# A change to a kernel

A Trainium2 kernel in raw Bass. Each change is traced through the code before it is run; then its result is given, and at the end why.

## The inputs

From the reference program:

~~~python
kernel_name = 'mk_adaln_d2_jaxref_r8_c1f089'
~~~

The reference program's inputs, by name, type and shape:

~~~text
L0_attn_x: float32 [4, 1024, 128]
L0_attn_Wq: float32 [128, 128]
L0_attn_Wk: float32 [128, 128]
L0_attn_Wv: float32 [128, 128]
L0_attn_Wo: float32 [128, 128]
L0_attn_bo: float32 [128]
L0_attn_rel_emb: float32 [32, 16]
L0_ffn_Wg: float32 [8, 128]
L0_ffn_W1: float32 [8, 256, 128]
L0_ffn_b1: float32 [8, 256]
L0_ffn_A1: float32 [8, 16, 128]
L0_ffn_B1: float32 [8, 256, 16]
L0_ffn_W2: float32 [8, 128, 256]
L0_ffn_b2: float32 [8, 128]
L0_ffn_A2: float32 [8, 16, 256]
L0_ffn_B2: float32 [8, 128, 16]
L0_ffn_W3: float32 [8, 256, 128]
L0_ffn_b3: float32 [8, 256]
L0_ffn_A3: float32 [8, 16, 128]
L0_ffn_B3: float32 [8, 256, 16]
L0_c: float32 [4, 128]
L0_wmod: float32 [128, 768]
L1_attn_Wq: float32 [128, 1024]
L1_attn_Wk: float32 [128, 1024]
L1_attn_Wv: float32 [128, 1024]
L1_attn_Wr: float32 [1024, 128]
L1_ffn_wqkv: float32 [2, 128, 1536]
L1_ffn_q_scale: float32 [2, 64]
L1_ffn_k_scale: float32 [2, 64]
L1_ffn_wo: float32 [2, 512, 128]
L1_ffn_ln_g: float32 [2, 128]
L1_ffn_ln_b: float32 [2, 128]
L1_ffn_w1: float32 [2, 128, 682]
L1_ffn_b1: float32 [2, 682]
L1_ffn_w2: float32 [2, 341, 128]
L1_ffn_b2: float32 [2, 128]
L1_c: float32 [4, 128]
L1_wmod: float32 [128, 768]
~~~

## The kernel

This version passes the check below. Parts that the changes do not touch are left out, as marked.

~~~python
import math
from contextlib import ExitStack
import numpy as np
import concourse.bass as bass
from concourse import mybir
F32 = mybir.dt.float32
F32R = mybir.dt.float32r
BF16 = mybir.dt.bfloat16
U32 = mybir.dt.uint32
ALU = mybir.AluOpType
ACT = mybir.ActivationFunctionType
AX = mybir.AxisListType.X
ds = bass.ds
P = 128
BATCH, SEQ, DIM = 4, 1024, 128
TOKENS = BATCH * SEQ
TILES = TOKENS // P
TB = SEQ // P
BANK = 512
HEADS = 16
PAIRS = BATCH * HEADS // 2
# ... lines 22 to 59 left out
def allocate(nc, ctx, g):
# ... lines 61 to 65 left out
    g.mod_cols = sb("mod_cols", [P, 2, 6, BATCH])
    g.gate_rows = sb("gate_rows", [P, 2, 2, BATCH, DIM])
# ... lines 68 to 74 left out
def setup(nc, g):
    stage_sems = []
    with ExitStack() as ctx:
# ... lines 78 to 82 left out
        cT = sb("cT", [P, 2, BATCH])
        silu_c = sb("silu_c", [P, 2, BATCH])
        silu_wide = sb("silu_wide", [P, 2, BATCH, P])
        wmod = sb("wmod", [P, 2, 6 * DIM])
        gabs = sb("gabs", [P, 2 * BATCH * DIM])
        gsgn = sb("gsgn", [P, 2 * BATCH * DIM])
        raw = sb("raw", [P, 2 * BATCH * DIM])
# ... lines 90 to 100 left out
        with nc.Block() as block:
            @block.sync
            def _(sp):
# ... lines 104 to 110 left out
                for b in range(BATCH):
# ... lines 112 to 129 left out
            def _(pe):
# ... lines 131 to 134 left out
                for l in range(2):
                    for j in range(6):
                        col = (l * 6 + j) * BATCH
                        mm = pe.matmul(g.ps[:, 0, col:col + BATCH], wmod[:, l, j * DIM:(j + 1) * DIM],
# ... lines 139 to 141 left out
                for l in range(2):
                    for n, j in enumerate((2, 5)):
                        for b in range(BATCH):
# ... lines 145 to 154 left out
            def _(dve):
                dve.wait_ge(silu_done, 1)
                dve.tensor_copy(silu_wide[:], silu_c[:].unsqueeze(3).to_broadcast([P, 2, BATCH, P])).then_inc(wide, 1)
# ... lines 158 to 180 left out
                dve.tensor_tensor(g.ga_bo[:], g.gate_rows[:, 0, 0], bo_row[:].unsqueeze(1).to_broadcast([P, BATCH, DIM]),
                                  ALU.mult).then_inc(step, 1)
def norm_modulate(nc, g, layer, which, add_ga_bo=False, shift=False):
    tag = f"n{layer}{which}_"
    stage_sems = []
    with ExitStack() as ctx:
# ... lines 187 to 198 left out
        with nc.Block() as block:
            @block.vector
            def _(dve):
                with dve.Fori(0, BATCH) as b:
# ... lines 203 to 225 left out
            def _(act):
                with act.Fori(0, BATCH) as b:
# ... lines 228 to 238 left out
            def _(pe):
                pe.sem_inc(turned, 1)
                pe.sem_inc(evacuated, 1)
                with pe.Fori(0, BATCH) as b:
# ... lines 243 to 363 left out
def at(it, jj, f):
    if isinstance(it, int):
# ... lines 366 to 368 left out
def wait(eng, sem, it, jj, f):
    v = at(it, jj, f)
    if not isinstance(v, int) or v > 0:
# ... lines 372 to 375 left out
    last = plan.JOBS // 4 - 1
# ... lines 377 to 383 left out
def batch_of(it, jj):
    return (4 * it + jj) // 16 if isinstance(it, int) else (it * 4 + jj) // 16
def attention(nc, g, layer):
# ... lines 387 to 393 left out
    with ExitStack() as ctx:
# ... lines 395 to 439 left out
        if layer == 0:
            stack_in = [sem(f"stack_in{n}") for n in range(2)]
            v_done = sem("v_done")
            table_done = sem("table_done")
        else:
# ... lines 445 to 448 left out
            v_done = sem("v_done")
# ... lines 450 to 453 left out
        with nc.Block() as block:
            @block.sync
            def _(sp):
# ... lines 457 to 478 left out
                else:
                    def pair(it, n):
                        if not (isinstance(it, int) and 2 * it + n == 0):
# ... lines 482 to 499 left out
            def _(pool):
# ... lines 501 to 515 left out
                def pair(it, n):
                    b = it // 4
                    if layer == 0:
                        head = (it % 4) * 4 + 2 * n
                        wait(pool, product_done, it, 2 * n, lambda J: plan.step(J - 2))
                        pool.tensor_copy(v[n][:, :, :, 0:8], g.v_all[:, ds(b * TB, TB), ds(head * 8, 16)].rearrange(
                            "p t (h d) -> p t h d", h=2)).then_inc(v_done, 1)
# ... lines 523 to 526 left out
                    else:
                        pool.wait_ge(weights_in, (it * 2 + n) * 112 + 112)
                        if not (isinstance(it, int) and 2 * it + n == 0):
# ... lines 530 to 533 left out
                    if not (isinstance(it, int) and it == 0):
# ... lines 535 to 545 left out
            def _(pe):
# ... lines 547 to 580 left out
                def turn(it, jj, J):
                    n = J // 2 % 2
                    for s in range(8):
# ... lines 584 to 610 left out
                        if job is not None and 0 <= job < JOBS:
                            lag = J - job
                            if kt == 0:
                                wait(pe, out_done, it, jj, lambda J2: J2 - lag)
                                wait(pe, v_done, it, jj, lambda J2: ((J2 - lag) // 2 + 1) * (1 if layer == 0 else 2))
# ... lines 616 to 628 left out
            def _(dve):
# ... lines 630 to 651 left out
                def turn(it, jj, J):
                    for s in range(8):
# ... lines 654 to 684 left out
                        if s == 1 and 0 <= J - 1 < JOBS:
# ... lines 686 to 688 left out
                            if not (isinstance(it, int) and J - 2 < 0):
# ... lines 690 to 694 left out
                        for key in plan.items(J, s):
# ... lines 696 to 698 left out
                            if key[0] == "y":
                                lag = J - key[1]
                                wait(dve, item_done, it, jj, lambda J2: plan.index["y", J2 - lag, 0] + 1)
                                if isinstance(it, int):
# ... lines 703 to 724 left out
            def _(act):
                def copy_v(it, jj, J, key):
                    _, p, n = key
                    t0 = 4 * (n - 8)
                    act.activation(v[p % 2][:, t0:t0 + 4].rearrange("p t h d -> p t (h d)"),
                                   shared.rearrange("p (t c) -> p t c", t=4), ACT.Copy).then_inc(v_done, 1)
                    if J is None:
                        act.wait_ge(v_done, n - 7)
                    else:
                        wait(act, v_done, it, jj, lambda J2: 2 * (J2 // 2 + 1) + n - 7)
# ... lines 735 to 984 left out
def local_attention(nc, g, layer):
    stage_sems = []
    with ExitStack() as ctx:
# ... lines 988 to 1018 left out
        square_done, v_done = sem("square_done"), sem("v_done")
        sum_done = sem("sum_done")
        floor_done = sem("floor_done")
        inv_done = sem("inv_done")
        rotate_done = sem("rotate_done")
        pool_step = sem("pool_step")
        rotated_done = sem("rotated_done")
        front_done = sem("front_done")
        q_out, k_out = sem("q_out"), sem("k_out")
        proj_done = sem("proj_done")
        z_done = sem("z_done")
        scores_done = sem("scores_done")
        min_done = sem("min_done")
        probs_done = sem("probs_done")
        inv_sum_done = sem("inv_sum_done")
        scaled_done = sem("scaled_done")
        turn_done = sem("turn_done")
        turned5, turned6 = sem("turned5"), sem("turned6")
        product_done = sem("product_done")
        out_done = sem("out_done")
        loaded, ready, tables, held = sem("loaded"), sem("ready"), sem("tables"), sem("held")
        held_dve = sem("held_dve")
        heads_of = lambda ap: ap.rearrange("p (h d) -> p h d", d=LDH)
        flat = lambda ap: ap.rearrange("p j t -> p (j t)")
        def reach(eng, sem, count):
            if not isinstance(count, int) or count > 0:
                eng.wait_ge(sem, count)
        def batches(eng, turn):
            for t in range(TB):
                turn(0, t)
            with eng.Fori(1, BATCH) as b:
                for t in range(TB):
                    turn(b, t)
        def exists(b, t, n):
            return not isinstance(b, int) or t - n >= 0
        with nc.Block() as block:
            @block.sync
            def _(sp):
                for dst, src in ((w[:], g.wqkv[layer]), (wo[:], g.wo[layer]), (rot[:], g.rotary), (mask[:], g.band)):
                    sp.dma_start(dst, src).then_inc(loaded, 16)
                for n, src in enumerate((g.q_scale, g.k_scale)):
                    sp.dma_start(scale_rows[:, n, :], src[layer].partition_broadcast(P)).then_inc(loaded, 16)
            @block.gpsimd
            def _(pool):
                def take(b, t):
                    pool.tensor_copy(h_tile[t % 2][:], g.zA[:, ds(b, 1), ds(t * P, P)].rearrange("p a t -> p (a t)"))\
                        .then_inc(h_done, 1)
                def front(n):
                    reach(pool, floor_done, n + 1)
                    settle(pool, held)
                    reach(pool, rotated_done, n)
                    settle(pool, held)
                    pool.tensor_tensor(inv_norm[:], squared_norm[:], minus_half[:], ALU.pow).then_inc(inv_done, 1)
                    reach(pool, rotate_done, n + 1)
                    settle(pool, held)
                    reach(pool, front_done, n)
                    settle(pool, held)
                    pool.tensor_tensor(rotated[:], by_cos[:], by_sin[:], ALU.add).then_inc(pool_step, 1)
                def over_norm(n):
                    reach(pool, pool_step, n + 1)
                    settle(pool, held)
                    reach(pool, inv_done, n + 1)
                    settle(pool, held)
                    pool.tensor_tensor(rotated[:], rotated[:], inv_norm[:].unsqueeze(2).to_broadcast([P, 16, LDH]),
                                       ALU.mult).then_inc(rotated_done, 1)
                def scale(k, s):
                    reach(pool, inv_sum_done, k + 1)
                    settle(pool, held)
                    pool.tensor_tensor(probs[s][:, :, P - LWIN:], probs[s][:, :, P - LWIN:],
                                       inv_sum[:, s, :].unsqueeze(2).to_broadcast([P, G, KEYS]), ALU.mult)\
                        .then_inc(scaled_done, 1)
                take(0, 0)
                take(0, 1)
                pool.memset(minus_half[:], -0.5)
                for t in probs + [k_ring] + q_T[0] + q_T[1]:
                    pool.memset(t[:], 0.0)
                pool.memset(v_ring[:, 0, :], 0.0).then_inc(ready, 1)
                pool.wait_ge(ready, 1)
                front(0)
                over_norm(0)
                pool.wait_ge(qkv_done, 1)
                take(0, 2)
# ... lines 1101 to 1108 stand in the diff
                    scale(2 * T + 1, 1)
                batches(pool, turn)
            @block.tensor
            def _(pe):
                def qkv(n, t):
                    reach(pe, h_done, n + 1)
                    reach(pe, rotate_done, n)
                    reach(pe, square_done, 2 * n)
# ... lines 1117 to 1123 stand in the diff
                    reach(pe, probs_done, k)
                    for j in range(G):
                        h = s * G + j
# ... lines 1127 to 1135 stand in the diff
                        for own in range(2):
                            col = j % 2 * 2 * P + own * P
                            mm = pe.transpose(g.ps[:, 5 + j // 2, col:col + P], probs[s][:, j, own * P:(own + 1) * P], g.ident[:])
                    mm.then_inc(turn_done, 1)
                def product(k, t, s):
                    reach(pe, turned5, k + 1)
                    reach(pe, turned6, k + 1)
                    reach(pe, out_done, k)
                    for pair in range(2):
                        for own in range(2):
                            for odd in range(2):
                                h = s * G + 2 * pair + odd
                                col = odd * 2 * P + own * P
                                mm = pe.matmul(g.ps[64 * odd:64 * odd + 64, 7, h // 2 * P:(h // 2 + 1) * P],
                                               v_ring[:, t + own, h * LDH:(h + 1) * LDH], probs_T[s][:, pair, col:col + P],
                                               start=(own == 0), stop=(own == 1), tile_position=(0, 64 * odd))
# ... lines 1152 to 1165 stand in the diff
                                              rotated[:, 8 * a + 2 * j:8 * a + 2 * j + 2, :].rearrange("p h d -> p (h d)"),
                                              g.ident[:])
# ... lines 1168 to 1185 stand in the diff
                        reach(pe, q_out, T + 1)
                        reach(pe, k_out, T + 1)
                    scores(2 * T + s, t, s)
                pe.wait_ge(loaded, 96)
                pe.wait_ge(ready, 1)
                qkv(0, 0)
                front_turn(0)
                qkv(1, 1)
# ... lines 1194 to 1201 stand in the diff
                pe.wait_ge(z_done, last)
                project(last)
            @block.scalar
            def _(act):
                def square(n):
                    reach(act, qkv_done, n + 1)
                    reach(act, sum_done, n)
                    for a in range(2):
                        act.activation(squares[:, a * INNER:(a + 1) * INNER], g.ps[:, a, :], ACT.Square).then_inc(square_done, 1)
                def take_v(n, t):
                    reach(act, qkv_done, n + 1)
                    act.activation(v_ring[:, t % TB + 1, :], g.ps[:, 2, :], ACT.Copy).then_inc(v_done, 1)
                def exps(k, s):
                    reach(act, min_done, k + 1)
                    reach(act, turn_done, k - 1)
                    reach(act, inv_sum_done, k - 1)
                    for j in range(G):
                        done = act.activation(probs[s][:, j, P - LWIN:], g.ps[:, 3 + j // 2, j % 2 * KEYS:(j % 2 + 1) * KEYS],
                                              ACT.Exp, bias=row_min[:, s, j:j + 1], scale=-1.0,
                                              accum_out=row_sum[:, s, j:j + 1])
                    done.then_inc(probs_done, 1)
                def evacuate(k, s):
                    reach(act, turn_done, k + 1)
                    reach(act, product_done, k - 1)
                    act.activation(probs_T[s][:, 1, :], g.ps[:, 6, :], ACT.Copy).then_inc(turned6, 1)
                def take_out(k, s):
                    reach(act, product_done, k + 1)
                    act.activation(flat(out_T[:, 2 * s:2 * s + 2, :]), g.ps[:, 7, 2 * s * P:2 * (s + 1) * P], ACT.Copy)\
                       .then_inc(out_done, 1)
                def take_k(n, t):
                    reach(act, front_done, n + 1)
                    t = t % TB + 1
                    act.activation(k_ring[:, :, t * P:(t + 1) * P], g.ps[:, 6, :].rearrange("p (j t) -> p j t", j=4), ACT.Copy)\
# ... lines 1235 to 1251 stand in the diff
                take_k(0, 0)
                square(1)
                take_v(1, 1)
                batches(act, turn)
                last = BATCH * TB - 1
                evacuate(2 * last + 1, 1)
                take_out(2 * last, 0)
                take_out(2 * last + 1, 1)
            @block.vector
            def _(dve):
                def rotate(n, t, a):
                    reach(dve, square_done, 2 * n + 1 + a)
                    if a == 0:
                        reach(dve, pool_step, n)
                    wide = [P, 8, LDH]
                    qk = heads_of(g.ps[:, a, :])
                    dve.tensor_tensor(by_cos[:, 8 * a:8 * a + 8, :], qk, rot[:, t % TB, a, 0, :].unsqueeze(1).to_broadcast(wide), ALU.mult)
                    for h in range(2):
                        d, o = slice(32 * h, 32 * h + 32), slice(32 - 32 * h, 64 - 32 * h)
                        last = dve.tensor_tensor(by_sin[:, 8 * a:8 * a + 8, d], qk[:, :, o],
                                                 rot[:, t % TB, a, 1, d].unsqueeze(1).to_broadcast([P, 8, 32]), ALU.mult)
                    if a == 1:
                        last.then_inc(rotate_done, 1)
                def sum_squares(n):
                    reach(dve, square_done, 2 * n + 2)
                    reach(dve, inv_done, n)
                    dve.tensor_reduce(squared_norm[:], heads_of(squares[:]), AX, ALU.add).then_inc(sum_done, 1)
                def floor_norm(n):
                    reach(dve, sum_done, n + 1)
                    dve.tensor_scalar(squared_norm[:], squared_norm[:], 1e-24, None, ALU.max).then_inc(floor_done, 1)
                def mins(k, t, s):
                    reach(dve, scores_done, k + 1)
                    settle(dve, held_dve)
                    for j in range(G):
                        sc = g.ps[:, 3 + j // 2, j % 2 * KEYS:(j % 2 + 1) * KEYS]
                        last = dve.tensor_tensor_reduce(out=sc, in0=sc, in1=mask[:, min(t, 1), :], scale=1.0, scalar=3e38,
                                                        op0=ALU.add, op1=ALU.min, accum_out=row_min[:, s, j:j + 1])
                    last.then_inc(min_done, 1)
                def invert_sum(k, s):
                    reach(dve, probs_done, k + 1)
                    reach(dve, scaled_done, k - 1)
                    dve.reciprocal(inv_sum[:, s, :], row_sum[:, s, :]).then_inc(inv_sum_done, 1)
                def evacuate(k, s):
                    reach(dve, turn_done, k + 1)
                    reach(dve, product_done, k - 1)
                    dve.tensor_copy(probs_T[s][:, 0, :], g.ps[:, 5, :]).then_inc(turned5, 1)
                def take_q(n, t):
                    reach(dve, front_done, n + 1)
                    for odd, rows in enumerate((TOP, LOW)):
                        last = dve.tensor_copy(flat(q_T[t % 2][odd][rows]), g.ps[rows, 5, :])
                    last.then_inc(q_out, 1)
                def add(n, b, t):
                    reach(dve, proj_done, n + 1)
                    for rows in (TOP, LOW):
                        last = dve.tensor_tensor(shifted(g.zB, rows, b, t * P, P), shifted(g.zA, rows, b, t * P, P),
                                                 g.ps[rows, 2, 0:P], ALU.add)
                    last.then_inc(z_done, 1)
# ... lines 1309 to 1327 stand in the diff
                    sc = scale_rows[:, a, :]
                    for h in range(2):
                        d, o = slice(32 * h, 32 * h + 32), slice(32 - 32 * h, 64 - 32 * h)
                        last = dve.tensor_tensor(rot[:, :, a, 1, d], rot[:, :, a, 1, d], sc[:, o].unsqueeze(1).to_broadcast([P, TB, 32]), ALU.mult)
                    last = dve.tensor_tensor(rot[:, :, a, 0, :], rot[:, :, a, 0, :], sc.unsqueeze(1).to_broadcast([P, TB, LDH]), ALU.mult)
                last.then_inc(tables, 1)
                dve.wait_ge(tables, 1)
                dve.tensor_scalar(rot[:, :, 0], rot[:, :, 0], -8.0, None, ALU.mult).then_inc(tables, 1)
                dve.wait_ge(tables, 2)
                rotate(0, 0, 0)
                rotate(0, 0, 1)
                sum_squares(0)
                floor_norm(0)
                take_q(0, 0)
                rotate(1, 1, 0)
                rotate(1, 1, 1)
                sum_squares(1)
                floor_norm(1)
                batches(dve, turn)
                last = BATCH * TB - 1
                add(last - 1, BATCH - 1, TB - 2)
                evacuate(2 * last + 1, 1)
                add(last, BATCH - 1, TB - 1)
def mlp(nc, g, layer):
    stage_sems = []
    with ExitStack() as ctx:
        ctx.callback(give_back, nc, stage_sems)
        def sb(name, shape, dt=F32):
            return ctx.enter_context(nc.sbuf_tensor(f"m{layer}_{name}", shape, dt))
        def sem(name):
            return kept(nc, stage_sems, f"m{layer}_{name}")
        CHUNKS = TOKENS // BANK
        SIZES = (P, P, LHID - 2 * P)
        w1 = sb("w1", [P, 2 * LHID])
        w1_scaled = sb("w1_scaled", [P, 2 * LHID])
        w2 = sb("w2", [P, 3, DIM])
        b1 = sb("b1", [P, 2, 3])
        cols = sb("cols", [P, 3])
        mean_of = sb("mean_of", [P, P])
        centred = sb("centred", [P, BANK])
        squares = sb("squares", [P, BANK])
        variance = sb("variance", [P, BANK])
        std = sb("std", [P, BANK])
        rstd = sb("rstd", [P, BANK])
        normed = [sb(f"normed{n}", [P, BANK]) for n in range(2)]
        gelu = [sb(f"gelu{n}", [P, BANK]) for n in range(2)]
        hidden = [sb(f"hidden{n}", [P, BANK]) for n in range(3)]
        loaded, ready, shift_mm, folded = sem("loaded"), sem("ready"), sem("shift_mm"), sem("folded")
        mean_done, centred_done, square_done, var_done, eps_done, std_done, rstd_done, normed_done = map(sem, (
            "mean_done", "centred_done", "square_done", "var_done", "eps_done", "std_done", "rstd_done", "normed_done"))
        up_done, gelu_done, hidden_done, down_done, z_done, held = map(sem, (
            "up_done", "gelu_done", "hidden_done", "down_done", "z_done", "held"))
        def unit_cols(k, j):
            start = k * LHID + j * P
            return slice(start, start + SIZES[j])
        def z_shifted(z, c):
            return z[:, ds(c // 2, 1), ds((c % 2) * BANK, BANK)].rearrange("p a t -> p (a t)")
        with nc.Block() as block:
            @block.sync
            def _(sp):
                for dst, src in ((w1[:], g.mw1[layer]), (w2[:], g.mw2[layer]), (b1[:], g.mb1[layer]), (cols[:], g.mcols[layer])):
                    sp.dma_start(dst, src).then_inc(loaded, 16)
            @block.gpsimd
            def _(pool):
                pool.memset(mean_of[:], 1.0 / DIM).then_inc(ready, 1)
            @block.tensor
            def _(pe):
                def mean(n, c):
                    pe.wait_ge(centred_done, n + 1)
                    pe.matmul(g.ps[:, 0, :], mean_of[:], z_shifted(g.zB, c), start=True, stop=True).then_inc(mean_done, 1)
                def var(n):
                    pe.wait_ge(square_done, n + 1)
                    pe.wait_ge(eps_done, n + 1)
                    pe.matmul(g.ps[:, 1, :], mean_of[:], squares[:], start=True, stop=True).then_inc(var_done, 1)
                def up(c, u, j):
                    i = 3 * u + j
                    pe.wait_ge(normed_done, c + 1)
                    pe.wait_ge(hidden_done, c * 3 + j + 1)
                    for k in range(2):
                        mm = pe.matmul(g.ps[0:SIZES[j], 2 + 2 * k + i % 2, :], w1_scaled[:, unit_cols(k, j)], normed[u][:],
                                       start=True, stop=True)
                    mm.then_inc(up_done, 1)
                def down(c, u, j):
                    pe.wait_ge(hidden_done, c * 3 + j + 3)
                    if j == 0:
                        pe.wait_ge(z_done, c + 1)
# ... lines 1414 to 1438 left out
            def _(act):
                def square(n):
                    act.wait_ge(centred_done, n + 2)
                    if not isinstance(n, int):
                        act.wait_ge(var_done, n)
                    act.activation(squares[:], centred[:], ACT.Square).then_inc(square_done, 1)
# ... lines 1445 to 1453 left out
                square(0)
                root(0)
                with act.Fori(0, CHUNKS // 2) as cc:
                    for u in range(2):
                        c = cc * 2 + u
                        gate(c, u, 0)
                        square(c + 1)
# ... lines 1461 to 1464 left out
            def _(dve):
                dve.sem_inc(eps_done, 1)
                dve.sem_inc(hidden_done, 2)
                dve.sem_inc(z_done, 2)
# ... lines 1469 to 1495 left out
                def add(c, u):
# ... lines 1497 to 1501 left out
                    last.then_inc(z_done, 1)
# ... lines 1503 to 1557 left out
def program(nc, g, stages=("l0a", "l0f", "l1a", "l1f")):
    with ExitStack() as ctx:
# ... lines 1560 to 1564 left out
        with ExitStack() as first:
            g.toeplitz_all = first.enter_context(nc.sbuf_tensor("toeplitz_all", [P, HEADS, 2 * P], F32))
            g.ga_bo = first.enter_context(nc.sbuf_tensor("ga_bo", [P, BATCH, DIM], F32))
# ... lines 1568 to 1579 left out
        if "l1f" in stages:
            g.zA = ctx.enter_context(nc.sbuf_tensor("zA", [P, BATCH, SEQ + 1], F32))
            g.zB = ctx.enter_context(nc.sbuf_tensor("zB", [P, BATCH, SEQ + 1], F32))
# ... lines 1583 to 1590 left out
def store(nc, g):
    stored = nc.alloc_semaphore("stored")
    with nc.Block() as block:
        @block.sync
        def _(sp):
            for b in range(BATCH):
                sp.dma_start(g.out[b], g.x[:, b * TB:(b + 1) * TB, :]).then_inc(stored, 16)
            sp.wait_ge(stored, 16 * BATCH)
def lay_out(inputs):
    f = {k: np.ascontiguousarray(v) for k, v in inputs.items()}
    a = {}
    a["x_in"] = f["L0_attn_x"].reshape(BATCH, TB, P, DIM).transpose(0, 2, 1, 3)
# ... lines 1603 to 1644 left out
_OUT = (BATCH, P, TB, DIM)
def kernel(**inputs):
# ... lines 1647 to 1661 left out
    return _np.ascontiguousarray(got.reshape(_OUT).transpose(0, 2, 1, 3).reshape(BATCH, SEQ, DIM))
~~~

## The check

Each version is built for the chip and then run in the instruction-level simulator with its race detector on. The run must end, and the outputs must be finite and agree with the reference within bounds. A version can fail by a data race, a semaphore race, a deadlock, NaN or inf, wrong values, a read of memory that it has not written, or a refusal by the build. The simulator fills memory that was never written with NaN and refuses most reads of bytes that still belong to an earlier tile.

## Change 1, to the kernel above

~~~diff
--- before.py
+++ after.py
@@ -1101,8 +1101,8 @@
                 def turn(b, t):
                     T = b * TB + t
                     front(T + 1)
+                    over_norm(T + 1)
                     scale(2 * T, 0)
-                    over_norm(T + 1)
                     reach(pool, qkv_done, T + 2)
                     ahead = t + 3
                     take(b if ahead < TB else (b + 1) % BATCH, ahead % TB)
@@ -1117,7 +1117,7 @@
                     for a in range(3):
                         if a == 2:
                             reach(pe, v_done, n)
-                            reach(pe, z_done, n - 3)
+                            reach(pe, z_done, n - 4)
                         mm = pe.matmul(g.ps[:, a, :], h_tile[t % 2][:], w[:, a * INNER:(a + 1) * INNER], start=True, stop=True)
                     mm.then_inc(qkv_done, 1)
                 def scores(k, t, s):
@@ -1127,9 +1127,12 @@
                         mm = pe.matmul(g.ps[:, 3 + j // 2, j % 2 * KEYS:(j % 2 + 1) * KEYS], q_T[t % 2][h % 2][:, h // 2, :],
                                        k_ring[:, h // 2, t * P + P - LWIN:(t + 2) * P], start=True, stop=True)
                     mm.then_inc(scores_done, 1)
-                def turn_probs(k, s):
+                def turn_probs(k, s, fronts=None):
                     reach(pe, scaled_done, k + 1)
                     if s == 0:
+                        reach(pe, q_out, fronts)
+                        reach(pe, k_out, fronts)
+                    else:
                         reach(pe, turned5, k)
                         reach(pe, turned6, k)
                     for j in range(G):
@@ -1152,14 +1155,14 @@
                     mm.then_inc(product_done, 1)
                 def project(n):
                     reach(pe, out_done, 2 * n + 2)
-                    reach(pe, v_done, n + 4 if not isinstance(n, int) else min(n + 4, BATCH * TB + 2))
+                    reach(pe, v_done, n + 5 if not isinstance(n, int) else min(n + 5, BATCH * TB + 2))
                     for j in range(4):
                         mm = pe.matmul(g.ps[:, 2, 0:P], wo[:, j, :], out_T[:, j, :], start=(j == 0), stop=(j == 3))
                     mm.then_inc(proj_done, 1)
                 def front_turn(n):
                     reach(pe, rotated_done, n + 1)
-                    reach(pe, turned5, 2 * n - 1)
-                    reach(pe, turned6, 2 * n - 1)
+                    reach(pe, turned5, 2 * n - 2)
+                    reach(pe, turned6, 2 * n - 2)
                     for a in range(2):
                         for j in range(4):
                             mm = pe.transpose(g.ps[:, 5 + a, j * P:(j + 1) * P],
@@ -1168,18 +1171,19 @@
                     mm.then_inc(front_done, 1)
                 def turn(b, t):
                     T = b * TB + t
+                    qkv(T + 2, t + 2)
                     scores_at(b, t, 0)
+                    if exists(b, t, 1):
+                        turn_probs(2 * T - 1, 1)
                     if exists(b, t, 2):
                         project(T - 2)
                     if exists(b, t, 1):
-                        turn_probs(2 * T - 1, 1)
                         product(2 * T - 2, (t - 1) % TB, 0)
-                    qkv(T + 2, t + 2)
                     scores_at(b, t, 1)
-                    turn_probs(2 * T, 0)
+                    front_turn(T + 1)
                     if exists(b, t, 1):
                         product(2 * T - 1, (t - 1) % TB, 1)
-                    front_turn(T + 1)
+                    turn_probs(2 * T, 0, fronts=T + 2)
                 def scores_at(b, t, s):
                     T = b * TB + t
                     if s == 0:
@@ -1194,8 +1198,6 @@
                 batches(pe, turn)
                 last = BATCH * TB - 1
                 project(last - 1)
-                pe.wait_ge(q_out, last + 2)
-                pe.wait_ge(k_out, last + 2)
                 turn_probs(2 * last + 1, 1)
                 product(2 * last, TB - 1, 0)
                 product(2 * last + 1, TB - 1, 1)
@@ -1235,17 +1237,17 @@
                        .then_inc(k_out, 1)
                 def turn(b, t):
                     T = b * TB + t
+                    square(T + 2)
+                    take_v(T + 2, t + 2)
                     exps(2 * T, 0)
                     if exists(b, t, 1):
                         evacuate(2 * T - 1, 1)
                         take_out(2 * T - 2, 0)
-                    square(T + 2)
+                    take_k(T + 1, t + 1)
                     exps(2 * T + 1, 1)
-                    take_v(T + 2, t + 2)
-                    evacuate(2 * T, 0)
-                    take_k(T + 1, t + 1)
                     if exists(b, t, 1):
                         take_out(2 * T - 1, 1)
+                    evacuate(2 * T, 0)
                 act.wait_ge(ready, 1)
                 square(0)
                 take_v(0, 0)
@@ -1309,19 +1311,19 @@
                 def turn(b, t):
                     T = b * TB + t
                     mins(2 * T, t, 0)
+                    if exists(b, t, 1):
+                        evacuate(2 * T - 1, 1)
+                    rotate(T + 2, t + 2, 0)
                     if exists(b, t, 2):
                         add(T - 2, b if t >= 2 else b - 1, (t - 2) % TB)
-                    if exists(b, t, 1):
-                        evacuate(2 * T - 1, 1)
                     invert_sum(2 * T, 0)
-                    rotate(T + 2, t + 2, 0)
+                    rotate(T + 2, t + 2, 1)
                     mins(2 * T + 1, t, 1)
-                    rotate(T + 2, t + 2, 1)
+                    take_q(T + 1, t + 1)
                     sum_squares(T + 2)
+                    evacuate(2 * T, 0)
                     invert_sum(2 * T + 1, 1)
                     floor_norm(T + 2)
-                    evacuate(2 * T, 0)
-                    take_q(T + 1, t + 1)
                 dve.wait_ge(loaded, 96)
                 dve.wait_ge(ready, 1)
                 for a in range(2):
~~~

### Trace

Step 1. Hunks in order.
- Pool `turn`: `over_norm(T + 1)` moves ahead of `scale(2 * T, 0)`; touches `rotated`, `rotated_done`.
- PE `qkv`: the `z_done` threshold goes from n-3 to n-4; bank 2.
- PE `turn_probs`: s=0 waits on `q_out`/`k_out` at `fronts`; s=1 keeps `turned5`/`turned6` at k; banks 5, 6.
- PE `project`: `v_done` n+5 (cap 34); bank 2. `front_turn`: `turned` 2n-2; banks 5, 6.
- PE `turn`: order is now qkv(T+2), scores(2T), probs(2T-1), project(T-2), product(2T-2), scores(2T+1), front(T+1), product(2T-1), probs(2T).
- PE tail: waits on `q_out`, `k_out` at last+2 removed.
- Act `turn`: square, take_v, exps(2T), evacuate(2T-1), take_out(2T-2), take_k, exps(2T+1), take_out(2T-1), evacuate(2T).
- DVE `turn`: mins(2T), evacuate(2T-1), rotate a=0, add, invert_sum(2T), rotate a=1, mins(2T+1), take_q, sum_squares, evacuate(2T), invert_sum(2T+1), floor_norm.

Step 2. Banks 5 and 6. PE write order is front(T+1), probs(2T), probs(2T+1), front(T+2). Does each write wait for the evacuation of the one before?
- front(n=T+1) needs `turned` >= 2T. `evacuate(k)` brings it to k+1, so evacuations 0..2T-1 are done; the previous writer was probs(2T-1). Exact.
- probs(2T) needs `q_out`, `k_out` >= T+2, which take_q(T+1) and take_k(T+1) supply. Exact.
- probs(2T+1) needs `turned` >= 2T+1, that is evacuate(2T). Exact.
At T=0, front(1) has threshold 0 and does not wait; the previous writer is front(0), and scores(0) earlier on PE waited for `q_out`, `k_out` >= 1. At T=31, fronts=33 equals last+2, the value of the removed tail waits. The MATMULs complete in program order, so these lines suffice.

Step 3. Bank 2. PE order is qkv(T+2) with a=2, project(T-2), qkv(T+3), project(T-1).
- qkv(n=T+2): `v_done` >= T+2 means take_v(T+1) is done; `z_done` >= T-2 means adds 0..T-3 are done. The previous project was T-3. Exact.
- project(T-2): `v_done` >= T+3, so take_v(T+2) has read. At T=2: 5, takes 0..4. At T=31: 34, takes 0..33. At project(30) the cap gives 34, the total.

Step 4. Tail of bank 2: project(29) runs in turn 31, then project(30) after the loop with no qkv between. The old qkv(33) waited `z_done` >= 30 after project(29); the new one waits 29, before it. Can project(30) overwrite what add(29) reads? Its own waits are `out_done` >= 62 and `v_done` >= 34. take_out(61) rests on product(61), which rests on evacuate(61), and that precedes add(29) on DVE, so those do not help. But probs(62), ahead of project(30) on PE, waits `q_out` >= 33, from take_q(32). On DVE in turn 31, add(29) comes before take_q(32). The Trainium skill's PSUM page gives VectorE a strict FIFO queue, and its VectorE page says the next op does not start until the pipe empties, apart from a warning about reads after writes. Here the question is a read of PSUM finished before a later op's completion, several ops later, including `mins` on a later PE result; it is ordered. project(31) waits `z_done` >= 31, add(30). Closed by `fronts=T + 2`.

Step 5. Does the new order deadlock? Middle turn T, assuming turn T-1 is finished on all engines.
- PE qkv(T+2): `h_done` T+3 from the take in pool turn T-1 (three takes before the loop); `rotate_done` T+2 from rotate(T+1); `square_done` 2T+4 from square(T+1). All earlier.
- Act square(T+2): `sum_done` T+2, from DVE turn T-1; then take_v, needed by project.
- scores(2T), mins(2T), exps(2T) follow one another. probs(2T-1) needs `scaled_done` 2T, the end of pool turn T-1.
- evacuate(2T-1) on both engines needs turn_done 2T and product_done 2T-2, from turn T-1.
- Pool front(T+1), over_norm(T+1) need floor_norm(T+1), rotate(T+1) and front_turn(T), all from turn T-1. So rotate(T+2, a=0), wanting `pool_step` T+2, does not depend on invert_sum(2T).
- front(T+1) needs `rotated_done` T+2 and `turned` 2T: available. Then take_k and take_q run; Act's take_k lies after take_out(2T-2), whose product precedes front(T+1) on PE.
- product(2T-1) needs `out_done` 2T-1, take_out(2T-2), ahead of take_k on Act. No loop.
- probs(2T) needs `scaled_done` 2T+1, from invert_sum(2T), which is before take_q on DVE.
- exps(2T+1) needs mins(2T+1) and `turn_done` 2T; invert_sum(2T+1) needs exps(2T+1) and `scaled_done` 2T. Act evacuate(2T) comes after take_out(2T-1), whose product precedes probs(2T). The pool's scale(2T+1) ends the turn.
No instruction waits on one behind it. At T=0 the `exists` guards drop product, project and their takers alike. The tail runs project(30), probs(63), product(62), product(63), project(31), matched by the Act and DVE tails.

Step 6. Rings written sooner. take_v(T+2) writes slot (t+2)%8+1, holding tile T-6; its readers were the products of tiles T-6 and T-5, the latter in turn T-4, before qkv(T+2) on PE. take_v waits on `qkv_done` T+3. Reads are served too: product of tile T-1 needs `v_done` T, and qkv already waited T+2. take_k(T+1) writes slot (t+1)%8+1 while scores of T read slots t and t+1; at t=7 that is slot 1 against 7 and 8. take_q(T+1) fills the other parity of `q_T`. Its last readers, the scores of T-1, are earlier on PE than front(T+1), hence than `front_done`.

Step 7. `out_T` and `probs_T`. project(T-2) reads takes 2T-4, 2T-3; take_out(2T-2) waits for product(2T-2), after project on PE. evacuate(k) waits `product_done` >= k-1, the last reader of `probs_T[s]`. product(k) waits `out_done` >= k, so bank 7 is never read while written.

Step 8. Banks 0, 1, 3, 4. rotate(n, a) waits `square_done` >= 2n+1+a, so ScalarE has left bank a even with work between the halves. scores(k) waits `probs_done` >= k, so exps(k-1) has left 3 and 4.

Step 9. SBUF scratch. rotate a=0 waits `pool_step` >= n before overwriting `by_cos`, `by_sin`; a=1 follows on DVE. sum_squares(n) waits `inv_done` >= n; floor_norm waits `sum_done`. over_norm waits `pool_step` and `inv_done`, and the next add into `rotated` waits `front_done`. exps(k) waits `turn_done` k-1 and `inv_sum_done` k-1, covering `probs[s]` and `row_sum`. The `settle` body is left out and its calls travel with their functions.

Step 10. Names and operands. `fronts=None` is used only with s=1, which never reads it. No tile, shape or operand is new, and each semaphore's incrementing engine is unchanged.

Step 11. Weighed: the thresholds shift in step with the moved calls. The riskiest access is project(30) writing bank 2 after add(29), ordered only through `reach(pe, q_out, fronts)` at 33. No fault found; a pass is forecast.

Verdict before the run: it passes the check (chance of passing: 88 in 100).

### Result

The version passed the check.

## Why change 1 passed

A near version failed with a data race:

~~~text
RaceCondition: Single-core race (core 0)
WRITE(t0_out_T) without proper synchronization with prior op READ(t0_out_T) which is PE instruction #13777, but this WRITE is only synchronized with PE instructions through #13776.
Prior Instruction I-11119 :  PE Matmult wait:S[t0_v_done]>=5 out=[dt.float32@ps_set+1024:[[4096, 128], [1, 128]]] in=[dt.float32@t0_out_T_set:[[512, 128], [1, 128]], dt.float32@t0_wo_set:[[512, 128], [1, 128]]] start_tensor_calc=True stop_tensor_calc=False tile_size=(128, 128) tile_position=(0, 0) 
[cut]
~~~

From that version to this one:

~~~diff
--- before.py
+++ after.py
@@ -1176,7 +1176,8 @@
                     if exists(b, t, 1):
                         turn_probs(2 * T - 1, 1)
-                        product(2 * T - 2, (t - 1) % TB, 0)
                     if exists(b, t, 2):
                         project(T - 2)
+                    if exists(b, t, 1):
+                        product(2 * T - 2, (t - 1) % TB, 0)
                     scores_at(b, t, 1)
                     front_turn(T + 1)
~~~

The place that could most easily have broken is `out_T`. `project(n)` reads it as `out_T[:, j, :]`. `take_out(k, s)` overwrites half of it, waiting only `reach(act, product_done, k + 1)`. Nothing in `take_out` names `project`, so the order of calls in the PE `turn` must carry the dependency. Here `project(T - 2)` stands before `product(2 * T - 2, ...)`. MATMULs complete in program order (the Trainium skill's TensorE page), so when that product increments `product_done`, the project's reads are over.

The near version puts the product first. Its message names a read by a PE Matmult with `S[t0_v_done]>=5`, `start_tensor_calc=True`. That is `project(0)`, since n + 5 = 5, in its j = 0 step at T = 2. The conflicting write is not printed; likely it is `take_out(2, 0)`, which waits `product_done` >= 3 and fills `out_T[:, 0:2, :]`. "only synchronized with PE instructions through #13776" fits: #13776 is likely the last matmul of `product(2, ...)`, just ahead of #13777, the project's.

The deciding rule can be read off the message: a semaphore covers PE work only up to the instruction that increments it. The kernel before the change also had project before that product.

On a chip. No chip run of this version is shown, and a pass in the simulator leaves that open.

The trace in hindsight. The forecast was right. Step 7 decided it: "take_out(2T-2) waits for product(2T-2), after project on PE", the order that the near version loses.

Step 11 is false in "ordered only through `reach(pe, q_out, fronts)` at 33". `invert_sum(62)` also follows `add(29)` on DVE, and probs(62) waits `scaled_done` >= 63 from `scale(62)`, which waits `inv_sum_done` >= 63.

Step 4 is false in "apart from a warning about reads after writes": the VectorE page also says a next op that is not held starts earlier. It is false too in "so those do not help": `take_out(61)`, which brings `out_done` to 62, follows `exps(63)` on ScalarE, and `exps(63)` waits `min_done` >= 64 from `mins(63)`, which follows `add(29)` on DVE.

Step 1 is false in "s=1 keeps `turned5`/`turned6` at k": before the change only s=0 had those waits, and the new `else:` moves them to s=1. Step 5 is false in placing `turn_done` 2T in turn T-1: it comes from probs(2T-1) in PE turn T, and only `product_done` 2T-2 comes from turn T-1.

Step 9 leaves the `settle` body, which is not printed. The run settles the deadlock and bank-2 doubts in the simulator.

To carry over. When calls are reordered on one engine, list for each buffer its last reader there and check that it still precedes the instruction whose semaphore releases the overwriting engine, as `project` must precede `product` before `take_out`.
